# A change to a kernel

A Trainium2 kernel in raw Bass. Each change is traced through the code before it is run; then its result is given, and at the end why.

## The inputs

From the reference program:

~~~python
kernel_name = 'mk_xattn_seq_d2_seqx_r4_9bab84'
~~~

The reference program's inputs, by name, type and shape:

~~~text
x: float32 [8, 256, 256]
ctx_768: float32 [8, 77, 192]
mask_BxS2_if1: int32 [8, 77]
L0_xattn_ln1_g: float32 [4, 256]
L0_xattn_ln1_b: float32 [4, 256]
L0_xattn_w_qkv: float32 [4, 256, 3072]
L0_xattn_w_sa_o: float32 [4, 1024, 256]
L0_xattn_b_sa_o: float32 [4, 256]
L0_xattn_ln2_g: float32 [4, 256]
L0_xattn_ln2_b: float32 [4, 256]
L0_xattn_w_q: float32 [4, 256, 1024]
L0_xattn_w_kv: float32 [4, 192, 2048]
L0_xattn_w_ca_o: float32 [4, 1024, 256]
L0_xattn_b_ca_o: float32 [4, 256]
L0_xattn_ln3_g: float32 [4, 256]
L0_xattn_ln3_b: float32 [4, 256]
L0_xattn_w_ff1: float32 [4, 256, 1024]
L0_xattn_b_ff1: float32 [4, 1024]
L0_xattn_w_ff2: float32 [4, 1024, 256]
L0_xattn_b_ff2: float32 [4, 256]
L1_xattn_Wq: float32 [256, 2048]
L1_xattn_Wk: float32 [192, 2048]
L1_xattn_Wv: float32 [192, 2048]
L1_xattn_Wo: float32 [2048, 256]
L1_xattn_gamma: float32 [256]
L1_xattn_beta: float32 [256]
~~~

## The kernel

This version passes the check below. Parts that the changes do not touch are left out, as marked.

~~~python
from contextlib import ExitStack
import concourse.bass as bass
from concourse import mybir
F32 = mybir.dt.float32
F32R = mybir.dt.float32r
I32 = mybir.dt.int32
ALU = mybir.AluOpType
ACT = mybir.ActivationFunctionType
AX = mybir.AxisListType
P = 128
L = 4
B = 8
S = 256
C = 256
H = 16
D = 64
KC = 77
KP = 78
HF = 8
EPS = 1e-5
SCALE = D ** -0.5
SCALE_F = 256 ** -0.5
NPAIR = H // 2
CH = 1024
NA_LOW, NB, NC, NA_HIGH = 4, 8, 4, 4
PER_LAYER = NA_LOW + NB + NC + NA_HIGH
NSTREAM = NA_HIGH + L * PER_LAYER
NCHUNK = NSTREAM + 12
CW = B * KP
QK_USES = NPAIR * B
LAYER_USES = 2 * QK_USES + B
A_V = {0: (0, 1), 1: (1, 0), 2: (1, 1), 3: (2, None), 5: (3, None), 7: (0, 0)}
A_VNTH = {0: 1, 1: 2, 2: 3, 3: 4, 5: 6, 7: 7}
# ... lines 34 to 42 stand in the diff
LOW_ORDER = [0, 2, 3, 1]
LOW_HI = ({0: (0, 1), 5: (6, 7)}, {})
LOW_HI_END = ({1: (2, 3), 3: (4, 5)}, {0: (2, 3), 2: (4, 5), 4: (6, 7)})
# ... lines 46 to 50 left out
def build(nc, x, ctx_t, mask, wts, par, rows, rows_f, out):
    with ExitStack() as ctx:
        def sb(name, shape, dt=F32):
            return ctx.enter_context(nc.sbuf_tensor(name, shape, dt))
        def sem(name):
            return ctx.enter_context(nc.semaphore(name))
        w0h, w0l = sb("w0h", [P, 8 * CH], F32R), sb("w0l", [P, 8 * CH], F32R)
        w1h, w1l = sb("w1h", [P, 8 * CH], F32R), sb("w1l", [P, 8 * CH], F32R)
        staged = sb("staged", [P, CH])
# ... lines 60 to 62 left out
        hTh, hTl = sb("hTh", [P, 2, S], F32R), sb("hTl", [P, 2, S], F32R)
# ... lines 64 to 66 left out
        qkh, qkl = sb("qkh", [P, 2, 512], F32R), sb("qkl", [P, 2, 512], F32R)
# ... lines 68 to 72 left out
        cTh, cTl = sb("cTh", [P, 2, CW], F32R), sb("cTl", [P, 2, CW], F32R)
        kbk = sb("kbk", [P, 2, 4 * KP], F32R)
# ... lines 75 to 93 left out
        pv = [ctx.enter_context(nc.psum_tensor(f"pv{i}", [P, 512], F32)) for i in range(2)]
        pj = ctx.enter_context(nc.psum_tensor("pj", [P, 512], F32))
        po = ctx.enter_context(nc.psum_tensor("po", [P, 512], F32))
        def f(ap):
            return ap.bitcast(F32)
# ... lines 99 to 104 stand in the diff
        stg_in = sem("stg_in")
        w_hi = sem("w_hi")
        w_lo = sem("w_lo")
# ... lines 108 to 119 left out
        pj_hi = sem("pj_hi")
        pj_free = sem("pj_free")
        v_full = sem("v_full")
        v_hi = sem("v_hi")
        v_free = sem("v_free")
        ctx_in = sem("ctx_in")
        ctx_b = sem("ctx_b")
# ... lines 127 to 134 left out
        a_pv = sem("a_pv")
# ... lines 136 to 141 left out
        b_sc = sem("b_sc")
# ... lines 143 to 191 left out
        GIVEN = 1
# ... lines 193 to 195 left out
        def mm3(pe, o, w, m, start, stop, lint=False):
            (wh, wl), (mh, ml) = w, m
            pe.matmul(o, wh, mh, start=start, stop=False, skip_group_check=lint)
            pe.matmul(o, wh, ml, start=False, stop=False, skip_group_check=lint)
            return pe.matmul(o, wl, mh, start=False, stop=stop, skip_group_check=lint)
        def mm2_rest(pe, o, w, m, stop, rest):
            (wh, wl), (mh, ml) = w, m
            pe.matmul(o, wh, mh, start=False, stop=False)
            if rest == "moving":
                return pe.matmul(o, wl, mh, start=False, stop=stop)
            return pe.matmul(o, wh, ml, start=False, stop=stop)
        def cols(pair, a, b):
            return pair[0][:, a:b], pair[1][:, a:b]
        W0, W1 = (w0h, w0l), (w1h, w1l)
        def following(b, mode):
            return 0 if mode == "last" else b + 1
        class At:
            def __init__(self, eng, l, b, ln_stage):
                keep = (lambda v: v if isinstance(v, int) else eng.snap(v))
                self.b, self.l = b, l
                self.past = l * QK_USES
                self.own = self.past + QK_USES
                self.t = keep(l * B + b)
                self.heads = keep(self.t * H)
                self.pairs = keep(self.t * NPAIR)
                base, each = ((1, NPAIR), (QK_USES + 1, NPAIR), (2 * QK_USES, 1))[ln_stage]
                self.uses = keep(l * LAYER_USES + b * each + base)
                self.lns = keep(l * 24 + b + ln_stage * 8)
                self.biases = keep(l * 24 + 8 * ln_stage + b)
                if ln_stage == 0:
# ... lines 226 to 233 stand in the diff
            if isinstance(b, int):
                return xres[:, b, :, :]
            return xres[:, bass.ds(b, 1), :, :].rearrange("p o q c -> p (o q) c")
        vb = pv[1]
# ... lines 238 to 251 left out
        def ln_apply(dve, b, n):
            dve.wait_ge(ln_rs, n + 1)
            dve.wait_ge(ln_hT, n + GIVEN)
# ... lines 255 to 258 left out
        def ln_turn(pe, use, n, bank=pj, full=pj_full, free=pj_free):
            pe.wait_ge(ln_nm, n + 1)
            pe.wait_ge(free, use - 1 + GIVEN)
            for c in range(2):
                for q in range(2):
                    last = pe.transpose(bank[:, c * S + q * P:c * S + (q + 1) * P],
                                        norm[:, q, c * P:(c + 1) * P], ident[:, :])
            last.then_inc(full, 1)
        def ln_raw(dve, st, use, bank=pj, full=pj_full, hi=pj_hi, free=pj_free):
            dve.wait_ge(full, use)
            gb = pk[:, (st - 1) * 4:st * 4] if st else pn[:, :]
            for c in range(2):
                dve.tensor_scalar(htr[:, c, :], bank[:, c * S:(c + 1) * S], gb[:, c:c + 1],
                                  gb[:, 2 + c:3 + c], ALU.mult, ALU.add).then_inc((hi, free)[c], 1)
        def ln_raw_act(act, st, use):
            act.wait_ge(v_full, use)
            gb = pk[:, (st - 1) * 4:st * 4] if st else pn[:, :]
            for c in range(2):
                act.activation(htr[:, c, :], vb[:, c * S:(c + 1) * S], ACT.Identity, bias=gb[:, 2 + c:3 + c],
                               scale=gb[:, c:c + 1]).then_inc((v_hi, v_free)[c], 1)
        def ln_hi(act, use, free=pj_free):
            act.wait_ge(free, use + GIVEN)
            act.activation(hTh[:, :, :], htr[:, :, :], ACT.Copy).then_inc(ln_hh, 1)
# ... lines 282 to 286 left out
        def split_half(pool, reg, dst, before, i):
            n, half_ = before + i // 2, i % 2
            if half_ == 0:
                pool.wait_ge(stg_in, (n - 2) * 16)
            src = staged[:, half_ * 512:(half_ + 1) * 512]
            if isinstance(dst, int):
                hi, lo = (w[:, dst + half_ * 512:dst + half_ * 512 + 512] for w in reg)
            else:
                hi, lo = (w[:, bass.ds(dst + half_ * 512, 512)] for w in reg)
            pool.tensor_tensor(hi, src, ones[:, :].to_broadcast([P, 512]), ALU.mult).then_inc(w_hi, 1)
            pool.wait_ge(w_hi, n * 2 + half_ + 1)
            last = pool.tensor_tensor(lo, src, f(hi), ALU.subtract)
            if half_:
                last.then_inc(w_lo, 1)
        def split_piece(pool, reg, dst, before, i):
            n, half_ = before + i // 4, i // 2 % 2
            src = staged[:, half_ * 512:(half_ + 1) * 512]
            if isinstance(dst, int):
                hi, lo = (w[:, dst + half_ * 512:dst + half_ * 512 + 512] for w in reg)
            else:
                hi, lo = (w[:, bass.ds(dst + half_ * 512, 512)] for w in reg)
            if i % 2 == 0:
                if half_ == 0:
                    pool.wait_ge(stg_in, (n - 2) * 16)
                pool.tensor_tensor(hi, src, ones[:, :].to_broadcast([P, 512]), ALU.mult).then_inc(w_hi, 1)
                return
# ... lines 313 to 318 stand in the diff
            return staged[:, i % 2 * 512:i % 2 * 512 + 512], cols(W0, at, at + 512)
        def low_hi(act, l, i):
            src, (hi, lo) = low_half(i)
            if i % 2 == 0:
                act.wait_ge(stg_in, (l * PER_LAYER + NA_HIGH + i // 2 - 2) * 16)
            act.activation(hi, src, ACT.Copy).then_inc(w_hi, 1)
        def low_lo(pool, l, i):
            src, (hi, lo) = low_half(i)
            pool.wait_ge(w_hi, (l * PER_LAYER + NA_HIGH) * 2 + i + 1)
            last = pool.tensor_tensor(lo, src, f(hi), ALU.subtract)
            if i % 2:
                last.then_inc(w_lo, 1)
        def a_qk_pe(pe, i, use, ln):
            pe.wait_ge(pj_free, use - 1 + GIVEN)
            pe.wait_ge(ln_hT, ln + GIVEN)
            at = QK_AT[i // 2] + (i % 2) * 512
# ... lines 335 to 368 left out
        def a_v_act(act, v, use):
            hi, lo, src = v_parts(v)
            act.wait_ge(v_full, use)
            act.activation(hi, src, ACT.Copy).then_inc(v_hi, 1)
        def a_v_dve(dve, v, use):
            hi, lo, src = v_parts(v)
            dve.wait_ge(v_hi, use)
            dve.tensor_tensor(lo, src, f(hi), ALU.subtract).then_inc(v_free, 1)
        def a_slot_pe(pe, a, s, mode, b0=None, c1=None):
            new, old = mode != "tail", (lambda k: s - k >= 0 or mode != "first")
            at = lambda k: old(k) and (new or s - k < 0)
# ... lines 380 to 407 left out
            if new:
                pe.wait_ge(pj_free, a.uses + s + GIVEN)
# ... lines 410 to 424 left out
            if new and s == A_LN:
                ln_turn(pe, a.vuses + A_LN_USE, a.lns + 1, vb, v_full, v_free)
            if mode == "last" and s == 7:
# ... lines 428 to 439 stand in the diff
            if at(2):
                p = (s - 2) % NPAIR
                pe.wait_ge(a_ol, a.pairs + (s - 2) + 1)
                if p == 4 and mode == "first":
                    pe.wait_ge(w_lo, a.l * PER_LAYER + NA_HIGH + 4)
# ... lines 445 to 448 left out
                for q in range(2):
                    qs = slice(q * P, (q + 1) * P)
                    w = O_AT + p * 256
                    last = mm3(pe, po[:, q * C:(q + 1) * C], (oth[:, p % 2, qs], otl[:, p % 2, qs]),
                               cols(W0, w, w + 256), p == 0 and q == 0, p == NPAIR - 1, lint=True)
# ... lines 454 to 461 stand in the diff
            new, old = mode != "tail", (lambda k: s - k >= 0 or mode != "first")
            at = lambda k: old(k) and (new or s - k < 0)
            N = lambda k, j: a.heads + (s - k) * 2 + j + 1
            def hi(j):
                act.wait_ge(a_tp, N(1, j))
                if old(2):
                    act.wait_ge(a_pv, N(2, j))
                elif a.l:
                    act.wait_ge(c_f2, a.past)
                act.activation(pth[:, j, :], pt[j][:, :], ACT.Copy).then_inc(a_ph, 1)
            def halves_meet(k, j):
                act.wait_ge(a_pv, N(k, j))
                src, dst = (slice(D, P), slice(0, D)) if j == 0 else (slice(0, D), slice(D, P))
                act.activation(part[dst, :], pv[0][src, j * S:(j + 1) * S], ACT.Copy).then_inc(a_pc, 1)
# ... lines 476 to 499 left out
            if mode == "first":
                for i in LOW_HI[a.l > 0].get(s, ()):
# ... lines 502 to 515 stand in the diff
                exp(1)
            if new and s in A_V and not (s == 7 and mode == "last"):
# ... lines 518 to 526 stand in the diff
                for i in LOW_HI_END[a.l > 0].get(s, ()):
                    low_hi(act, a.l, i)
        def a_slot_dve(dve, a, s, mode, b, b0=None):
            new, old = mode != "tail", (lambda k: s - k >= 0 or mode != "first")
            at = lambda k: old(k) and (new or s - k < 0)
# ... lines 532 to 539 left out
            def lo(j):
                dve.wait_ge(a_ph, N(1, j))
                dve.tensor_tensor(ptl[:, j, :], pt[j][:, :], f(pth[:, j, :]), ALU.subtract).then_inc(a_pl, 1)
            def add(k, j):
                p = (s - k) % NPAIR
                dve.wait_ge(a_pc, N(k, j))
                if j == 0 and old(k + 2):
                    dve.wait_ge(a_ol, a.pairs + (s - k) - 1)
# ... lines 548 to 576 left out
            if new and s == 3:
                ln_apply(dve, following(b, mode), a.lns + 1)
            if at(1):
# ... lines 580 to 594 stand in the diff
            dve.wait_ge(full, count)
            dve.wait_ge(xb, xbs)
# ... lines 597 to 609 left out
        def a_slot_pool(pool, a, s, mode, b, l):
            new, old = mode != "tail", (lambda k: s - k >= 0 or mode != "first")
            at = lambda k: old(k) and (new or s - k < 0)
# ... lines 613 to 618 left out
            if new:
# ... lines 620 to 627 left out
                if s == 5:
                    if mode == "first":
                        pool.wait_ge(par_in, a.l * 32 + 32)
                    pool.wait_ge(ln_nm, a.lns + 1)
# ... lines 632 to 643 left out
            if mode == "first":
                for i in LOW_LO_END[l > 0].get(s, ()):
                    low_lo(pool, l, i)
# ... lines 647 to 687 stand in the diff
            w = BV + i * 512
            mm3(pe, vb[0:KC, 0:256], (ch[:, 0, :], cl[:, 0, :]), cols(W1, w, w + 256), True, False)
            last = mm2_rest(pe, vb[0:KC, 0:256], (ch[:, 1, :], None), cols(W1, w + 256, w + 512), True,
                            "stationary")
            last.then_inc(v_full, 1)
        def b_v_act(act, i, use):
            act.wait_ge(v_full, use)
            act.activation(vhl[0:KC, i % 2, 0, :, 0:D], vb[0:KC, 0:256].rearrange("p (h d) -> p h d", h=4),
                           ACT.Copy).then_inc(v_hi, 1)
        def b_v_dve(dve, i, use):
            dve.wait_ge(v_hi, use)
            dve.tensor_tensor(vhl[0:KC, i % 2, 0, :, D:2 * D],
                              vb[0:KC, 0:256].rearrange("p (h d) -> p h d", h=4),
                              f(vhl[0:KC, i % 2, 0, :, 0:D]), ALU.subtract).then_inc(v_free, 1)
# ... lines 702 to 716 left out
        def b_scores_pe(pe, a, p, mode):
            old = lambda k: p - k >= 0 or mode != "first"
# ... lines 719 to 724 stand in the diff
                pe.wait_ge(a_ex, a.own * 2 - 1 + p)
            for q in range(2):
                qs = slice(q * P, (q + 1) * P)
                last = mm3(pe, sc[m][:, q * 2 * KP:(q + 1) * 2 * KP], (qkh[:, m, qs], qkl[:, m, qs]),
                           (kbk[:, m, 0:2 * KP], kbk[:, m, 2 * KP:4 * KP]), True, True)
            last.then_inc(b_sc, 1)
        def b_out_pe(pe, a, p, mode):
            new, old = mode != "tail", (lambda k: p - k >= 0 or mode != "first")
            N = lambda k: a.pairs + (p - k) + 1
            if old(3) and (new or p - 3 < 0):
# ... lines 735 to 741 stand in the diff
                    pe.wait_ge(a_ot, a.own * 2)
                for j in range(2):
                    v = vhl[0:KC, (pp // 2) % 2, 0, (pp % 2) * 2 + j, :]
# ... lines 745 to 748 left out
        def b_proj_pe(pe, a, p, mode):
            new, old = mode != "tail", (lambda k: p - k >= 0 or mode != "first")
            N = lambda k: a.pairs + (p - k) + 1
            if old(5) and (new or p - 5 < 0):
                pp = (p - 5) % NPAIR
# ... lines 754 to 758 left out
                for q in range(2):
                    qs = slice(q * P, (q + 1) * P)
                    w = BO + pp * 256
                    last = mm3(pe, po[:, q * C:(q + 1) * C], (oth[:, pp % 2, qs], otl[:, pp % 2, qs]),
                               cols(W1, w, w + 256), pp == 0 and q == 0, pp == NPAIR - 1, lint=True)
                last.then_inc(b_op, 1)
        def b_slot_pe(pe, a, p, mode, b):
# ... lines 766 to 778 stand in the diff
            N = lambda k: a.pairs + (p - k) + 1
            m = p % 2
# ... lines 781 to 792 left out
        def b_slot_act(act, a, p, mode):
            new, old = mode != "tail", (lambda k: p - k >= 0 or mode != "first")
            N = lambda k: a.pairs + (p - k) + 1
            if old(2) and (new or p - 2 < 0):
                m = p % 2
                act.wait_ge(b_tp, N(2))
                if old(4):
                    act.wait_ge(b_pv, N(4))
                else:
                    act.wait_ge(a_pv, a.own * 2)
                act.activation(pth[0:KC, m, :], pt[m][0:KC, :], ACT.Copy).then_inc(b_ph, 1)
# ... lines 804 to 812 stand in the diff
                    act.wait_ge(b_ot, a.pairs2 + (p - 4) * 2 + 2)
                for j in range(2):
                    src, dst = (slice(D, P), slice(0, D)) if j == 0 else (slice(0, D), slice(D, P))
                    last = act.activation(part[dst, :], pv[0][src, j * S:(j + 1) * S], ACT.Copy)
                last.then_inc(b_pc, 1)
            if new:
                b_exp_act(act, a, p, mode)
            if new and p % 2 == 0:
                if old(3):
# ... lines 822 to 828 stand in the diff
            dve.reciprocal(rsum[:, n, :], psums[:, n, :]).then_inc(b_rc, 1)
        def b_top_dve(dve, a, p):
            m = p % 2
            dve.wait_ge(b_sc, a.pairs + p + 1)
            dve.tensor_reduce(nmax[:, m, :], sc[m][:, 0:4 * KP].rearrange("p (g k) -> p g k", g=4)[:, :, 0:KC],
                              AX.X, ALU.max, negate=True).then_inc(b_mx, 1)
        def b_slot_dve(dve, a, p, mode, b):
            new, old = mode != "tail", (lambda k: p - k >= 0 or mode != "first")
            N = lambda k: a.pairs + (p - k) + 1
            m = p % 2
# ... lines 839 to 845 stand in the diff
                dve.wait_ge(b_ph, N(2))
                dve.tensor_tensor(ptl[0:KC, m, :], pt[m][0:KC, :], f(pth[0:KC, m, :]), ALU.subtract)\
                    .then_inc(b_pl, 1)
# ... lines 849 to 855 stand in the diff
                n = (p - 3) % 2
                dve.wait_ge(b_pc, N(3))
                if old(5):
                    dve.wait_ge(b_ol, N(5))
                else:
                    dve.wait_ge(a_ol, a.own - 4 + p)
                for j in range(2):
                    r = slice(D * j, D * j + D)
                    dve.tensor_tensor(otr[r, n, :], pv[0][r, j * S:(j + 1) * S], part[r, :], ALU.add)\
                        .then_inc(b_ot, 1)
            if new:
                if p == 1:
                    ln_stats(dve, following(b, mode), a.lns + 1)
# ... lines 869 to 875 stand in the diff
                last = dve.tensor_copy(dst, f(src[:, :, b * KP:(b + 1) * KP]) if isinstance(b, int)
                                       else f(src[:, :, bass.ds(b * KP, KP)]))
            last.then_inc(ctx_b, 1)
        def b_slot_pool(pool, a, p, mode, b, l):
            new, old = mode != "tail", (lambda k: p - k >= 0 or mode != "first")
            N = lambda k: a.pairs + (p - k) + 1
            if old(1) and (new or p - 1 < 0):
                n = (p - 1) % 2
                pool.wait_ge(b_rc, N(1))
                v = prob[:, n, 0:4 * KC].rearrange("p (g k) -> p g k", g=4)
                pool.tensor_tensor(v, v, rsum[:, n, :].unsqueeze(2).to_broadcast([P, 4, KC]), ALU.mult)\
                    .then_inc(b_nm, 1)
            if old(4) and (new or p - 4 < 0):
                if old(6):
                    pool.wait_ge(b_op, N(6))
                else:
# ... lines 892 to 899 stand in the diff
                pool.wait_ge(ln_nm, a.lns + 1)
                add_bias(pool, b, 1)
# ... lines 902 to 905 left out
        def c_slot_pe(pe, a, m, mode, b0=None):
# ... lines 907 to 926 left out
            if new:
                pe.wait_ge(ln_hT, a.lns + 1 + GIVEN)
# ... lines 929 to 943 left out
            if b0:
                b_proj_pe(pe, b0, m, "tail")
# ... lines 946 to 951 stand in the diff
                ln_hi(act, a.uses + 1)
            if m >= 4 or mode != "first":
                act.wait_ge(c_gw, N(4))
            else:
# ... lines 956 to 961 stand in the diff
            N = lambda k: a.pairs + (m - k) + 1
            dve.wait_ge(c_gl, N(0))
# ... lines 964 to 977 left out
        def c_slot_dve(dve, a, m, mode, b):
            if m == 3 and mode != "first":
                residual(dve, c_f2, a.pairs, c_xr, b - 1, a.biases, pv[0])
            if mode != "tail":
                if m == 7:
                    ln_lo(dve, a.lns + 1)
                c_copy_dve(dve, a, m, mode)
                c_norm_dve(dve, a, m, mode, b)
        def c_rest_pool(pool, a, m):
            N = lambda k: a.pairs + (m - k) + 1
            pool.wait_ge(c_gh, N(0))
            pool.tensor_tensor(g_lo[m % 4], g_raw[m % 4], f(g_hi[m % 4]), ALU.subtract).then_inc(c_gw, 1)
        def c_slot_pool(pool, a, m, mode, b):
            if m == 2:
                ln_rstd(pool, a.lns + 1)
            c_rest_pool(pool, a, m)
# ... lines 994 to 1005 stand in the diff
                return At(eng, l, b, stage)
            a = at(0)
            for i in range(begin, 8):
                slot(a, i, "first", 0)
            with eng.Fori(1, B - 1) as b:
                a = at(b)
                for i in range(8):
                    slot(a, i, "steady", b)
            a = at(B - 1)
            for i in range(8):
                slot(a, i, "last", B - 1)
# ... lines 1017 to 1060 left out
        def product_dst(u):
            base = 4096 * (u // 8) + (u % 8) * 512
# ... lines 1063 to 1312 left out
        def final_pool(pool):
            def slot(t, b4, k, mode):
# ... lines 1315 to 1326 left out
        def _(sp):
            sp.sem_inc(out_done, 16)
            xin = x.rearrange("b (q p) c -> p b q c", p=P)
            sp.dma_start(xres[:, 0:1, :, :], xin[:, 0:1, :, :]).then_inc(x_in, 16)
            sp.dma_start(staged[:, :], wts[0, :, :]).then_inc(stg_in, 16)
            sp.dma_start(landed[:, 4 * CH:5 * CH], wts[1, :, :]).then_inc(first_in[0], 16)
            for e, raw in enumerate((ctx_raw0, ctx_raw1)):
                sp.dma_start(raw, ctx_t[e, :, :]).then_inc(ctx_in, 16)
            sp.dma_start(landed[:, 5 * CH:6 * CH], wts[2, :, :]).then_inc(first_in[1], 16)
            sp.dma_start(landed[:, 3 * CH:4 * CH], wts[3, :, :]).then_inc(first_in[2], 16)
            sp.dma_start(xres[:, 1:2, :, :], xin[:, 1:2, :, :]).then_inc(x_next, 16)
# ... lines 1338 to 1347 stand in the diff
            pe.wait_ge(setup_g, 2)
            ln_turn(pe, 1, 0, vb, v_full, v_free)
            pe.wait_ge(w_lo, 1)
            a_qk_pe(pe, 0, 1, 1)
            pe.wait_ge(w_lo, 2)
            a_v_pe(pe, A_V[7], 2, 1)
            for l in range(L):
                need = {2: 1, 3: 2, 5: 3}
                def a_slot(a, s, mode, b):
                    if mode == "first" and s == 1 and l == 0:
                        pe.wait_ge(w_lo, 3)
                    if mode == "first" and s in need:
                        pe.wait_ge(w_lo, l * PER_LAYER + NA_HIGH + need[s])
                    a_slot_pe(pe, a, s, mode, None, At(pe, l - 1, B, 2) if l and s == 0 and mode == "first" else None)
                batches(pe, 0, l, a_slot)
                a, b0 = At(pe, l, B, 0), At(pe, l, 0, 1)
# ... lines 1364 to 1375 stand in the diff
                    a_qk_pe(pe, 0, a.uses + 1, a.lns + 1)
                c_slot_pe(pe, a, 1, "tail")
                if l + 1 < L:
                    a_v_pe(pe, A_V[7], a.vuses, a.lns + 1)
                else:
# ... lines 1381 to 1384 left out
        def _(act):
# ... lines 1386 to 1395 left out
            for k in (1, 2, 3):
                act.wait_ge(first_in[k - 1], 16)
                if k == 1:
                    act.wait_ge(w_hi, 2)
                act.activation(first_dst(k)[0], landing[(None, 6, 7, 0)[k]], ACT.Copy).then_inc(w_hi, 2)
# ... lines 1401 to 1403 left out
            act.activation(cTh[64:P, 1, :], f(cTl[64:P, 1, :]), ACT.Copy).then_inc(setup_g, 1)
            for l in range(L):
# ... lines 1406 to 1408 left out
                params(l)
                batches(act, 0, l, lambda a, s, mode, b: a_slot_act(act, a, s, mode))
# ... lines 1411 to 1422 stand in the diff
                    a_qk_act(act, 0, a.uses + 1)
                    a_v_act(act, A_V[7], a.vuses)
# ... lines 1425 to 1427 left out
        def _(dve):
            dve.sem_inc(pj_free, GIVEN)
            dve.sem_inc(v_free, GIVEN)
            dve.sem_inc(ln_hT, GIVEN)
# ... lines 1432 to 1434 left out
            dve.memset(f(kbk[:, :, :]), 0.0).then_inc(setup_v, 1)
# ... lines 1436 to 1438 left out
            dve.wait_ge(stg_in, 16)
            hi, lo = first_dst(0)
            dve.tensor_copy(hi, staged[:, :]).then_inc(w_hi, 2)
            ln_apply(dve, 0, 0)
            dve.wait_ge(w_hi, 2)
            dve.tensor_tensor(lo, staged[:, :], f(hi), ALU.subtract).then_inc(w_lo, 1)
# ... lines 1445 to 1447 left out
            dve.wait_ge(w_hi, 4)
            dve.tensor_tensor(first_dst(1)[1], landing[6], f(first_dst(1)[0]), ALU.subtract).then_inc(w_lo, 1)
            a_qk_dve(dve, 0, 1)
            for l in range(L):
                batches(dve, 0, l, lambda a, s, mode, b: a_slot_dve(dve, a, s, mode, b))
                a, b0 = At(dve, l, B, 0), At(dve, l, 0, 1)
                a_slot_dve(dve, a, 0, "tail", B, b0)
# ... lines 1455 to 1461 stand in the diff
                    for i in ((), (0,), (1, 2))[m]:
                        c_copy_dve(dve, c0, i, "first")
                    c_norm_dve(dve, c0, m, "first", 0)
# ... lines 1465 to 1471 stand in the diff
                else:
                    c_slot_dve(dve, a, 3, "tail", B)
# ... lines 1474 to 1476 left out
        def _(pool):
# ... lines 1478 to 1490 left out
            pool.wait_ge(w_lo, 2)
            for k in (2, 3):
                pool.wait_ge(w_hi, 2 * k + 2)
                hi, lo = first_dst(k)
                pool.tensor_tensor(lo, landing[(None, 6, 7, 0)[k]], f(hi), ALU.subtract).then_inc(w_lo, 1)
            for l in range(L):
# ... lines 1497 to 1503 stand in the diff
                    for i in ((), (0,), (1, 2), (3,))[m]:
# ... lines 1505 to 1511 stand in the diff
    import numpy as np
    def tiles(w, n):
# ... lines 1514 to 1583 left out
~~~

## The check

Each version is built for the chip and then run in the instruction-level simulator with its race detector on. The run must end, and the outputs must be finite and agree with the reference within bounds. A version can fail by a data race, a semaphore race, a deadlock, NaN or inf, wrong values, a read of memory that it has not written, or a refusal by the build. The simulator fills memory that was never written with NaN and refuses most reads of bytes that still belong to an earlier tile. The race detector takes semaphore waits and drains, with what follows from them, as order. Queue order serves between TensorE's matmuls and transposes, except in the row-tile case below; on another engine it does not order a compute instruction's write after an earlier compute instruction's read, whatever the distance. It also counts as data races, when nothing orders them, two engines on one PSUM bank and 32-partition quadrant, reads included; two matmuls from different row tiles of one tiling mode into one bank and quadrant; and two Pool instructions in which different Q7 cores both read or both write the same 16 partitions, the cores being counted from each operand's start partition. A wait on an engine's compute instruction covers its earlier compute instructions. Most reads of SBUF or PSUM bytes last written under another tensor's name are refused, padding included.

## Change 1, to the kernel above

~~~diff
--- before.py
+++ after.py
@@ -34,9 +34,24 @@
 A_LN, A_LN_USE = 4, 5
 A_V_DONE = [1, 3, 4, 6]
 A_VUSES = 7
-B_VUSES = 5
-B_V_OF = [1, 2, 3, 5]
-LAYER_VUSES = (A_VUSES + B_VUSES) * B
+K_NEAR = 3
+K_REST = {(0, 1): 2, (0, 3): 3, (0, 7): 1, (1, 1): 4, (1, 3): 5, (1, 7): 6, (2, 1): 7}
+def b_bank_uses():
+    n, of = 2, {("k", 0): 1}
+    for b in range(B):
+        for p in range(NPAIR):
+            if p % 2 == 0:
+                of["v", b, p // 2] = n
+                n += 1
+            if (b, p) in K_REST:
+                of["k", K_REST[b, p]] = n
+                n += 1
+            if p == 5:
+                of["ln", b] = n
+                n += 1
+    return of, n - 1
+B_USE_OF, B_VUSES = b_bank_uses()
+LAYER_VUSES = A_VUSES * B + B_VUSES
 O_AT = 0
 QK_AT = [4 * CH, 6 * CH, 7 * CH, 3 * CH]
 V_AT = [5 * CH, 5 * CH + 512, 2 * CH, 2 * CH + 512]
@@ -99,6 +114,9 @@
         x_in = sem("x_in")
         par_in = sem("par_in")
         pn_in = sem("pn_in")
+        k_near = sem("k_near")
+        k_rest = sem("k_rest")
+        k_in = [[sem(f"k_in{m}{j}") for j in range(2)] for m in range(2)]
         x_next = sem("x_next")
         x_rest = sem("x_rest")
         first_in = [sem(f"first_in{i}") for i in range(3)]
@@ -226,8 +244,7 @@
                     self.vuses = keep(l * LAYER_VUSES + b * A_VUSES + 2)
                 if ln_stage == 1:
                     self.pairs2 = keep(self.t * H)
-                    self.vuses = keep(l * LAYER_VUSES + A_VUSES * B + b * B_VUSES + 1)
-                    self.contexts = keep(l * B + b)
+                    self.vuses = l * LAYER_VUSES + A_VUSES * B + 1
                 if ln_stage == 2:
                     self.vuses = keep(l * LAYER_VUSES + LAYER_VUSES + 2)
         def xs(b):
@@ -313,6 +330,20 @@
             pool.wait_ge(w_hi, n * 2 + half_ + 1)
             last = pool.tensor_tensor(lo, src, f(hi), ALU.subtract)
             if half_:
+                last.then_inc(w_lo, 1)
+        def high_half(i):
+            at = 4 * CH + i * 512
+            return staged[:, i % 2 * 512:i % 2 * 512 + 512], cols(W0, at, at + 512)
+        def high_hi(act, l, i):
+            src, (hi, lo) = high_half(i)
+            if i % 2 == 0:
+                act.wait_ge(stg_in, (l * PER_LAYER + PER_LAYER + i // 2 - 2) * 16)
+            act.activation(hi, src, ACT.Copy).then_inc(w_hi, 1)
+        def high_lo(pool, l, i):
+            src, (hi, lo) = high_half(i)
+            pool.wait_ge(w_hi, (l * PER_LAYER + PER_LAYER) * 2 + i + 1)
+            last = pool.tensor_tensor(lo, src, f(hi), ALU.subtract)
+            if i % 2:
                 last.then_inc(w_lo, 1)
         def low_half(i):
             at = LOW_ORDER[i // 2] * CH + i % 2 * 512
@@ -428,12 +459,12 @@
                 pe.wait_ge(w_lo, a.l * PER_LAYER + NA_HIGH + NA_LOW + NB)
                 if a.l == 0:
                     pe.wait_ge(setup_g, 5)
-                b_qk_pe(pe, 0, a.uses + NPAIR, a.lns + 2, 0)
+                b_qk_pe(pe, 0, a.uses + NPAIR, a.lns + 2, True)
             elif new:
                 a_qk_pe(pe, (s + 1) % NPAIR, a.uses + s + 1, a.lns + (2 if s == 7 else 1))
             if b0:
                 b_scores_pe(pe, b0, 0, "first")
-                b_qk_pe(pe, 1, b0.uses + 1, b0.lns + 1, 0)
+                b_qk_pe(pe, 1, b0.uses + 1, b0.lns + 1, True)
             if at(1):
                 turn(1)
                 out_of(1, 0)
@@ -454,8 +485,10 @@
                 last.then_inc(a_op, 1)
             if new and s in A_V and not (s == 7 and mode == "last"):
                 a_v_pe(pe, A_V[s], a.vuses + A_VNTH[s], a.lns + (2 if s == 7 else 1))
+            if mode == "last" and s == 7:
+                k_rest_pe(pe, 0, a.vuses + A_VNTH[7])
             if b0:
-                b_v_pe(pe, 0, b0.vuses + B_V_OF[0], 0)
+                b_v_pe(pe, 0, b0.vuses + B_USE_OF["v", 0, 0], 0)
             if at(1):
                 out_of(1, 1)
         def a_slot_act(act, a, s, mode, b0=None):
@@ -502,14 +535,14 @@
                     low_hi(act, a.l, i)
             if mode == "last" and s == 7:
                 act.wait_ge(a_sc, a.heads + 2 * s)
-                b_qk_act(act, 0, a.uses + NPAIR)
+                b_qk_act(act, 0, a.uses + NPAIR, True)
             elif new:
                 if old(1):
                     act.wait_ge(a_sc, a.heads + 2 * s)
                 a_qk_act(act, (s + 1) % NPAIR, a.uses + s + 1)
             if b0:
                 act.wait_ge(a_sc, a.heads)
-                b_qk_act(act, 1, b0.uses + 1)
+                b_qk_act(act, 1, b0.uses + 1, True)
             if new and s == 6:
                 ln_hi(act, a.vuses + A_LN_USE, v_free)
             if new:
@@ -518,9 +551,12 @@
                 if old(2):
                     act.wait_ge(a_pv, N(2, 1))
                 a_v_act(act, A_V[s], a.vuses + A_VNTH[s])
+            if mode == "last" and s == 7:
+                act.wait_ge(a_pv, N(2, 1))
+                k_rest_act(act, 0, a.vuses + A_VNTH[7])
             if b0:
                 act.wait_ge(a_pv, a.heads - 4)
-                b_v_act(act, 0, b0.vuses + B_V_OF[0])
+                b_v_act(act, 0, b0.vuses + B_USE_OF["v", 0, 0])
             if at(1):
                 halves_meet(1, 1)
             if mode == "first":
@@ -580,15 +616,17 @@
                 lo(1)
                 add(1, 0)
             if mode == "last" and s == 7:
-                b_qk_dve(dve, 0, a.uses + NPAIR)
+                b_qk_dve(dve, 0, a.uses + NPAIR, True)
             elif new:
                 a_qk_dve(dve, (s + 1) % NPAIR, a.uses + s + 1)
             if b0:
-                b_qk_dve(dve, 1, b0.uses + 1)
+                b_qk_dve(dve, 1, b0.uses + 1, True)
             if new:
                 inverse(1)
             if new and s in A_V and not (s == 7 and mode == "last"):
                 a_v_dve(dve, A_V[s], a.vuses + A_VNTH[s])
+            if mode == "last" and s == 7:
+                k_rest_dve(dve, 0, a.vuses + A_VNTH[7])
             if at(1):
                 add(1, 1)
         def residual(dve, full, count, done, b, xbs, bank=po):
@@ -647,41 +685,62 @@
                 for i in A_PIECES_FIRST_END.get(s, ()):
                     split_piece(pool, W1, b * CH, l * PER_LAYER + b + NA_HIGH + NA_LOW, i)
         BQ, BK, BV, BO = 0, 2 * CH, 4 * CH, 6 * CH
-        def ctxs(t, e, b, n):
-            if isinstance(b, int):
-                return t[:, e, b * KP:b * KP + n]
-            return t[:, e, bass.ds(b * KP, n)]
+        KN = K_NEAR * KP
+        def k_store(p):
+            reg, at = ((w0h, 4 * CH + p * 2 * CW) if p < 3 else (w0l, 4 * CH + (p - 3) * 2 * CW) if p < 6
+                       else ((w1h, w1l)[p - 6], BK))
+            return reg[:, at:at + 2 * CW].rearrange("p (t n) -> p t n", t=2)
         cbh = qkh[:, :, S:S + KP]
         cbl = qkl[:, :, S:S + KP]
-        def b_qk_pe(pe, i, use, ln, ctx_b):
+        def k_product(pe, o, p, a, b):
+            w = BK + p * 256
+            mm3(pe, o, cols(W1, w, w + P), (cTh[:, 0, a:b], cTl[:, 0, a:b]), True, False)
+            return mm2_rest(pe, o, cols(W1, w + P, w + 2 * P), (cTh[:, 1, a:b], None), True, "moving")
+        def b_qk_pe(pe, i, use, ln, near):
             pe.wait_ge(pj_free, use - 1 + GIVEN)
             pe.wait_ge(ln_hT, ln + GIVEN)
+            if near:
+                k_product(pe, pj[:, S:S + KN], i, 0, KN)
             for c in range(2):
                 w = BQ + i * 256 + c * P
-                mm3(pe, pj[:, 0:S], cols(W1, w, w + P), (hTh[:, c, :], hTl[:, c, :]), c == 0, c == 1)
-            w = BK + i * 256
-            mm3(pe, pj[:, S:S + KP], cols(W1, w, w + P),
-                (ctxs(cTh, 0, ctx_b, KP), ctxs(cTl, 0, ctx_b, KP)), True, False)
-            last = mm2_rest(pe, pj[:, S:S + KP], cols(W1, w + P, w + 2 * P), (ctxs(cTh, 1, ctx_b, KP), None),
-                            True, "moving")
+                last = mm3(pe, pj[:, 0:S], cols(W1, w, w + P), (hTh[:, c, :], hTl[:, c, :]), c == 0, c == 1)
             last.then_inc(pj_full, 1)
-        def b_qk_act(act, i, use):
+        def b_qk_act(act, i, use, near):
             act.wait_ge(pj_full, use)
+            if near:
+                act.activation(k_store(i)[:, 0, 0:KN], pj[:, S:S + KN], ACT.Copy)
+            act.activation(qkh[:, i % 2, 0:S], pj[:, 0:S], ACT.Copy, scale=SCALE).then_inc(pj_hi, 1)
+        def b_qk_dve(dve, i, use, near):
+            dve.wait_ge(pj_hi, use)
+            if near:
+                dve.tensor_tensor(k_store(i)[:, 1, 0:KN], pj[:, S:S + KN], f(k_store(i)[:, 0, 0:KN]),
+                                  ALU.subtract).then_inc(k_near, 1)
             m = i % 2
-            act.activation(qkh[:, m, 0:S], pj[:, 0:S], ACT.Copy, scale=SCALE)
+            dve.scalar_tensor_tensor(qkl[:, m, 0:S], pj[:, 0:S], SCALE, f(qkh[:, m, 0:S]), ALU.mult, ALU.subtract)\
+                .then_inc(pj_free, 1)
+        def k_rest_pe(pe, i, use):
+            pe.wait_ge(v_free, use - 1 + GIVEN)
+            k_product(pe, vb[:, 0:CW - KN], i, KN, CW).then_inc(v_full, 1)
+        def k_rest_act(act, i, use):
+            act.wait_ge(v_full, use)
+            act.activation(k_store(i)[:, 0, KN:CW], vb[:, 0:CW - KN], ACT.Copy).then_inc(v_hi, 1)
+        def k_rest_dve(dve, i, use):
+            dve.wait_ge(v_hi, use)
+            dve.tensor_tensor(k_store(i)[:, 1, KN:CW], vb[:, 0:CW - KN], f(k_store(i)[:, 0, KN:CW]),
+                              ALU.subtract)
+            dve.sem_inc(k_rest, 1)
+        def k_fetch(sp, l, b, p):
+            n, m = (l * B + b) * NPAIR + p, p % 2
+            if b == 0:
+                sp.wait_ge(k_near, l * NPAIR + p + 1)
+            if b == K_NEAR and p == 0:
+                sp.wait_ge(k_rest, (l + 1) * NPAIR)
+            if n >= 2:
+                sp.wait_ge(b_sc, n - 1)
             for j in range(2):
                 r = slice(D * j, D * j + D)
-                last = act.activation(kbk[r, m, j * KP:(j + 1) * KP], pj[r, S:S + KP], ACT.Copy)
-            last.then_inc(pj_hi, 1)
-        def b_qk_dve(dve, i, use):
-            dve.wait_ge(pj_hi, use)
-            m = i % 2
-            dve.scalar_tensor_tensor(qkl[:, m, 0:S], pj[:, 0:S], SCALE, f(qkh[:, m, 0:S]), ALU.mult, ALU.subtract)
-            for j in range(2):
-                r = slice(D * j, D * j + D)
-                last = dve.tensor_tensor(kbk[r, m, 2 * KP + j * KP:2 * KP + (j + 1) * KP],
-                                         pj[r, S:S + KP], f(kbk[r, m, j * KP:(j + 1) * KP]), ALU.subtract)
-            last.then_inc(pj_free, 1)
+                sp.dma_start(f(kbk[r, m, :]).rearrange("p (t n) -> p t n", t=2)[:, :, j * KP:(j + 1) * KP],
+                             f(k_store(p)[r, :, b * KP:(b + 1) * KP])).then_inc(k_in[m][j], 16)
         def b_v_pe(pe, i, use, b):
             ch, cl = (t[:, :, b * KP:b * KP + KC] for t in (cTh, cTl))
             pe.wait_ge(v_free, use - 1 + GIVEN)
@@ -719,6 +778,8 @@
             N = lambda k: a.pairs + (p - k) + 1
             m = p % 2
             pe.wait_ge(pj_free, a.uses + p + GIVEN)
+            for j in range(2):
+                pe.wait_ge(k_in[m][j], 16 * ((a.pairs + p) // 2 + 1))
             if old(2):
                 pe.wait_ge(b_ex, N(2))
             else:
@@ -735,7 +796,7 @@
                 pp = (p - 3) % NPAIR
                 m = pp % 2
                 pe.wait_ge(b_pl, N(3))
-                pe.wait_ge(v_free, a.vuses + B_V_OF[pp // 2] - (B_VUSES if p < 3 else 0) + GIVEN)
+                pe.wait_ge(v_free, a.vuses + B_USE_OF["v", a.b - (p < 3), pp // 2] + GIVEN)
                 if old(4):
                     pe.wait_ge(b_ot, a.pairs2 + (p - 4) * 2 + 2)
                 else:
@@ -766,13 +827,16 @@
             b_turn_pe(pe, a, p, mode)
             nxt = p == 7
             if not (nxt and mode == "last"):
-                b_qk_pe(pe, (p + 1) % NPAIR, a.uses + p + 1, a.lns + (2 if nxt else 1), b + 1 if nxt else b)
+                b_qk_pe(pe, (p + 1) % NPAIR, a.uses + p + 1, a.lns + (2 if nxt else 1), b == 0 and not nxt)
             b_scores_pe(pe, a, p, mode)
             b_out_pe(pe, a, p, mode)
             if p % 2 == 0:
-                b_v_pe(pe, p // 2, a.vuses + B_V_OF[p // 2], b)
+                b_v_pe(pe, p // 2, a.vuses + B_USE_OF["v", b, p // 2], b)
+            if (b, p) in K_REST:
+                k = K_REST[b, p]
+                k_rest_pe(pe, k, a.vuses + B_USE_OF["k", k])
             if p == 5:
-                ln_turn(pe, a.vuses + 4, a.lns + 1, vb, v_full, v_free)
+                ln_turn(pe, a.vuses + B_USE_OF["ln", b], a.lns + 1, vb, v_full, v_free)
             b_proj_pe(pe, a, p, mode)
         def b_exp_act(act, a, p, mode):
             old = lambda k: p - k >= 0 or mode != "first"
@@ -804,9 +868,9 @@
             if new:
                 if not (p == 7 and mode == "last"):
                     act.wait_ge(b_sc, a.pairs + p)
-                    b_qk_act(act, (p + 1) % NPAIR, a.uses + p + 1)
+                    b_qk_act(act, (p + 1) % NPAIR, a.uses + p + 1, a.b == 0 and p < 7)
                 if p == 6:
-                    ln_hi(act, a.vuses + 4, v_free)
+                    ln_hi(act, a.vuses + B_USE_OF["ln", a.b], v_free)
             if old(3) and (new or p - 3 < 0):
                 act.wait_ge(b_pv, N(3))
                 if old(4):
@@ -822,7 +886,10 @@
                     act.wait_ge(b_pv, N(3))
                 else:
                     act.wait_ge(a_pv, a.own * 2)
-                b_v_act(act, p // 2, a.vuses + B_V_OF[p // 2])
+                b_v_act(act, p // 2, a.vuses + B_USE_OF["v", a.b, p // 2])
+            if new and (a.b, p) in K_REST:
+                k = K_REST[a.b, p]
+                k_rest_act(act, k, a.vuses + B_USE_OF["k", k])
         def b_inverse_dve(dve, a, p):
             n = p % 2
             dve.wait_ge(b_ex, a.pairs + p + 1)
@@ -839,7 +906,11 @@
             if old(1) and (new or p - 1 < 0) and not (mode == "first" and p == 1):
                 b_inverse_dve(dve, a, p - 1)
             if new and p % 2 == 1:
-                b_v_dve(dve, p // 2, a.vuses + B_V_OF[p // 2])
+                b_v_dve(dve, p // 2, a.vuses + B_USE_OF["v", b, p // 2])
+            before = (b, p - 1) if p else (b - 1, 7)
+            if new and before in K_REST:
+                k = K_REST[before]
+                k_rest_dve(dve, k, a.vuses + B_USE_OF["k", k])
             if p == 5 and mode != "first":
                 residual(dve, b_op, a.pairs, b_xr, b - 1, a.biases)
             if old(2) and (new or p - 2 < 0):
@@ -849,7 +920,7 @@
             if new:
                 b_top_dve(dve, a, p)
                 if not (p == 7 and mode == "last"):
-                    b_qk_dve(dve, (p + 1) % NPAIR, a.uses + p + 1)
+                    b_qk_dve(dve, (p + 1) % NPAIR, a.uses + p + 1, b == 0 and p < 7)
                 if p == 6:
                     ln_lo(dve, a.lns + 1)
             if old(3) and (new or p - 3 < 0):
@@ -869,7 +940,7 @@
                 if p == 3:
                     ln_apply(dve, following(b, mode), a.lns + 1)
                 if p == 5:
-                    ln_raw(dve, 2 if mode == "last" else 1, a.vuses + 4, vb, v_full, v_hi, v_free)
+                    ln_raw(dve, 2 if mode == "last" else 1, a.vuses + B_USE_OF["ln", b], vb, v_full, v_hi, v_free)
         def context_to_fixed(dve, b, free, value):
             dve.wait_ge(free, value)
             for src, dst in ((cTh, cbh), (cTl, cbl)):
@@ -892,8 +963,8 @@
                     pool.wait_ge(a_op, a.own - 5 + p)
                 pair_hi(pool, b_ot, a.pairs2 + (p - 4) * 2 + 2, b_oh, p % 2)
                 pair_lo(pool, b_oh, b_ol, N(4), p % 2)
-            if new and p in (1, 4):
-                split_half(pool, W0, b * CH, l * PER_LAYER + b + NA_HIGH + NA_LOW + NB, p // 4)
+            if new and p == 1:
+                split_half(pool, W0, b // 2 * CH, l * PER_LAYER + b // 2 + NA_HIGH + NA_LOW + NB, b % 2)
             if new and p == 2:
                 ln_rstd(pool, a.lns + 1)
             if new and p == 5:
@@ -946,6 +1017,7 @@
             if new and m == 4:
                 ln_turn(pe, a.uses + 1, a.lns + 1)
         def c_slot_act(act, a, m, mode):
+            new = mode != "tail"
             N = lambda k: a.pairs + (m - k) + 1
             act.wait_ge(c_f1, N(0))
             if m == 7:
@@ -956,6 +1028,8 @@
                 act.wait_ge(b_tp, a.own - 1 + m // 2)
             act.activation(g_raw[m % 4], f1[m % 4][:, 0:S], ACT.Gelu, bias=pk[:, 8 + m:9 + m])\
                 .then_inc(c_gl, 1)
+            if new and m == (6 if mode == "first" else 1):
+                high_hi(act, a.l, a.b)
             if mode == "last" and a.l + 1 < L and m in (5, 6):
                 low_hi(act, a.l + 1, m - 5)
         def c_copy_dve(dve, a, m, mode):
@@ -994,12 +1068,14 @@
             if m == 5:
                 pool.wait_ge(ln_nm, a.lns + 1)
                 add_bias(pool, b, 2)
+            if m == (6 if mode == "first" else 1):
+                high_lo(pool, a.l, b)
             if mode == "last" and a.l + 1 < L and m >= 6:
                 low_lo(pool, a.l + 1, m - 6)
-        def b_batches(eng, l, slot, begin):
+        def b_batches(eng, stage, l, slot, begin):
             for b in range(B):
-                a = At(eng, l, b, 1)
-                for p in range(0 if b else begin, NPAIR):
+                a = At(eng, l, b, stage)
+                for p in range(0 if b else begin, 8):
                     slot(a, p, "first" if b == 0 else "last" if b == B - 1 else "steady", b)
         def batches(eng, stage, l, slot, begin=0):
             def at(b):
@@ -1338,10 +1414,22 @@
             sp.wait_ge(w_lo, 1)
             sp.dma_start(staged[:, :], wts[NA_HIGH, :, :]).then_inc(stg_in, 16)
             sp.dma_start(xres[:, 2:B, :, :], xin[:, 2:B, :, :]).then_inc(x_rest, 16)
-            with sp.Fori(NA_HIGH + 1, NSTREAM) as k:
-                sp.wait_ge(w_lo, k)
-                sp.dma_start(staged[:, :], wts[bass.ds(k, 1), :, :].rearrange("o p n -> p (o n)"))\
-                    .then_inc(stg_in, 16)
+            def stage(a, b):
+                with sp.Fori(a, b) as k:
+                    sp.wait_ge(w_lo, k)
+                    sp.dma_start(staged[:, :], wts[bass.ds(k, 1), :, :].rearrange("o p n -> p (o n)"))\
+                        .then_inc(stg_in, 16)
+            for l in range(L):
+                base = l * PER_LAYER + NA_HIGH
+                stage(base + 1, base + 13)
+                for b in range(B):
+                    for p in range(NPAIR):
+                        k_fetch(sp, l, b, p)
+                        if b % 2 and p == 6:
+                            k = base + 13 + b // 2
+                            sp.wait_ge(w_lo, k)
+                            sp.dma_start(staged[:, :], wts[k, :, :]).then_inc(stg_in, 16)
+                stage(base + 17, min(base + 21, NSTREAM))
             final_sync(sp)
         @block.tensor
         def _(pe):
@@ -1364,12 +1452,12 @@
                 a_slot_pe(pe, a, 0, "tail", b0)
                 b_slot_pe(pe, b0, 1, "first", 0)
                 a_slot_pe(pe, a, 1, "tail")
-                b_batches(pe, l, lambda a, p, mode, b: b_slot_pe(pe, a, p, mode, b), 2)
+                b_batches(pe, 1, l, lambda a, p, mode, b: b_slot_pe(pe, a, p, mode, b), 2)
                 a, c0 = At(pe, l, B, 1), At(pe, l, 0, 2)
                 pe.wait_ge(w_lo, (l + 1) * PER_LAYER + NA_HIGH)
                 for m in range(5):
                     c_slot_pe(pe, c0, m, "first", a)
-                batches(pe, 2, l, lambda a, m, mode, b: c_slot_pe(pe, a, m, mode), 5)
+                b_batches(pe, 2, l, lambda a, m, mode, b: c_slot_pe(pe, a, m, mode), 5)
                 a = At(pe, l, B, 2)
                 c_slot_pe(pe, a, 0, "tail")
                 if l + 1 < L:
@@ -1411,12 +1499,12 @@
                 act.dma_start(pn[:, :], par[l + 1, :, 0:4]).then_inc(pn_in, 16)
                 a, b0 = At(act, l, B, 0), At(act, l, 0, 1)
                 a_slot_act(act, a, 0, "tail", b0)
-                b_batches(act, l, lambda a, p, mode, b: b_slot_act(act, a, p, mode), 1)
+                b_batches(act, 1, l, lambda a, p, mode, b: b_slot_act(act, a, p, mode), 1)
                 a, c0 = At(act, l, B, 1), At(act, l, 0, 2)
                 for m in range(3):
                     b_slot_act(act, a, m, "tail")
                     c_slot_act(act, c0, m, "first")
-                batches(act, 2, l, lambda a, m, mode, b: c_slot_act(act, a, m, mode), 3)
+                b_batches(act, 2, l, lambda a, m, mode, b: c_slot_act(act, a, m, mode), 3)
                 act.activation(warm[:, :], eps[:, :], ACT.Exp)
                 if l + 1 < L:
                     a = At(act, l, B, 2)
@@ -1455,7 +1543,7 @@
                 for p in (1, 2):
                     b_slot_dve(dve, b0, p, "first", 0)
                 a_slot_dve(dve, a, 2, "tail", B)
-                b_batches(dve, l, lambda a, p, mode, b: b_slot_dve(dve, a, p, mode, b), 3)
+                b_batches(dve, 1, l, lambda a, p, mode, b: b_slot_dve(dve, a, p, mode, b), 3)
                 a, c0 = At(dve, l, B, 1), At(dve, l, 0, 2)
                 for m in range(3):
                     b_slot_dve(dve, a, m, "tail", B)
@@ -1465,7 +1553,7 @@
                 for m in (3, 4):
                     c_slot_dve(dve, c0, m, "first", 0)
                 b_slot_dve(dve, a, 5, "tail", B)
-                batches(dve, 2, l, lambda a, m, mode, b: c_slot_dve(dve, a, m, mode, b), 5)
+                b_batches(dve, 2, l, lambda a, m, mode, b: c_slot_dve(dve, a, m, mode, b), 5)
                 a = At(dve, l, B, 2)
                 if l + 1 < L:
                     a_qk_dve(dve, 0, a.uses + 1)
@@ -1497,7 +1585,7 @@
                 batches(pool, 0, l, lambda a, s, mode, b: a_slot_pool(pool, a, s, mode, b, l))
                 a, b0 = At(pool, l, B, 0), At(pool, l, 0, 1)
                 a_slot_pool(pool, a, 0, "tail", B, l)
-                b_batches(pool, l, lambda a, p, mode, b: b_slot_pool(pool, a, p, mode, b, l), 0)
+                b_batches(pool, 1, l, lambda a, p, mode, b: b_slot_pool(pool, a, p, mode, b, l), 0)
                 a, c0 = At(pool, l, B, 1), At(pool, l, 0, 2)
                 for m in range(4):
                     b_slot_pool(pool, a, m, "tail", B, l)
@@ -1505,7 +1593,7 @@
                         c_rest_pool(pool, c0, i)
                     if m == 2:
                         ln_rstd(pool, c0.lns + 1)
-                batches(pool, 2, l, lambda a, m, mode, b: c_slot_pool(pool, a, m, mode, b), 4)
+                b_batches(pool, 2, l, lambda a, m, mode, b: c_slot_pool(pool, a, m, mode, b), 4)
             barrier(pool, 1)
             final_pool(pool)
 def _chunks(v):
~~~

### Trace

1. Hunks, in order.
- Constants: `b_bank_uses`, `B_USE_OF`, `B_VUSES`, `LAYER_VUSES` renumber the uses of bank `vb` (`pv[1]`).
- Semaphores: `k_near`, `k_rest` and four `k_in` are added.
- `At`: `vuses` of stage 1 becomes one base per layer.
- `high_half`, `high_hi`, `high_lo`: W0 columns 4*CH on, `staged`, `w_hi`, `w_lo`.
- A slots (PE, ACT, DVE): `b_qk_*` gets `near`; at "last" s == 7 `k_rest_*` for pair 0 is added on `vb`.
- `k_store`, `k_product`, `b_qk_*`, `k_rest_*`, `k_fetch`: the keys go into W0/W1 and come to `kbk` by DMA.
- B slots: waits on `k_in`, new use numbers, `K_REST` calls.
- Pool in B: one `split_half` per batch instead of two.
- C slots: `high_hi`/`high_lo`, once per batch.
- `b_batches` takes a stage; the C batches are unrolled.
- `sp`: staging loops interleaved with `k_fetch`.

2. Use numbers of `vb`. `of["k", 0]` = 1 and n starts at 2. Batch 0 gives v0 = 2, k2 = 3, v1 = 4, k3 = 5, v2 = 6, ln = 7, v3 = 8, k1 = 9. In total 1 + 8*5 + 7 = 48, so LAYER_VUSES = 56 + 48 = 104. For l = 0 stage 1 has `vuses` = 57, so k0 is use 58 and v(0,0) is use 59. From the A side, b = 7: `a.vuses` = 49 + 2 = 51, plus `A_VNTH[7]` = 7, is 58. The two agree. The last B use is 57 + 48 = 105, and stage 2 gives 104 + 2 = 106. The numbers run on without a gap.

3. Does PE issue them in that order? `b_slot_pe` does v, then the K_REST call, then ln at p == 5, as the generator does. The numbering is settled.

4. Space and banks. `pj[:, S:S + KN]` is 256 + 234 = 490 columns, below 512. `vb[:, 0:CW - KN]` is 390 columns. The key product is complete before the query group's start flag clears written-bits; the PSUM page says that flag clears bits, not data, so the key data remain for ACT.

5. Does `k_store` overwrite weights still in use? Pairs 0-2 take 3*1248 = 3744 columns from 4096 in w0h, and 3-5 the same in w0l. These held the A weights; the last A projection is i = 7 at s = 6, and ACT writes only after `pj_full` of the later B projection. Pairs 6 and 7 take columns 2048-3295 of w1h and w1l. Near part 6, written for (0, 5), covers 2048-2281 and 2672-2905, the weights of pairs 0, 2 and 3. Their rests are at A's end, (0,1) and (0,3), earlier on PE. Rest 6 at (1,7) covers 2282-2671 and 2906-3295, pairs 0-4; rests 1 and 4 were at (0,7) and (1,1). The placement holds.

6. Who hands `vb` back after a key rest? `k_rest_pe` waits `v_free` for use - 1 + GIVEN and increments `v_full`. `k_rest_act` increments `v_hi`. `k_rest_dve` runs:
`dve.tensor_tensor(k_store(i)[:, 1, KN:CW], vb[...], ..., ALU.subtract)` and then `dve.sem_inc(k_rest, 1)`.
There is no `then_inc(v_free, 1)`. Every other use ends with one: `a_v_dve`, `b_v_dve`, `ln_raw` with c == 1, `ln_raw_act`.

7. Counts for l = 0. GIVEN adds 1. Uses 1 to 57 add 57, so `v_free` = 58. `k_rest_pe(pe, 0, 58)` waits for 57 + 1 = 58 and passes. The value remains 58 after DVE finishes the pair. Next `a_slot_pe(pe, a, 0, "tail", b0)` calls `b_v_pe(pe, 0, 59, 0)`, which waits for 58 + 1 = 59. Only a later use of `vb` could add one, and PE is the engine that starts each use. PE stops there for good, and ACT's `v_full` wait for 59 with it.

8. Can a left-out line supply the missing increment? In the passing code every wait that starts a use is on use - 1 + GIVEN with one increment per use, so the hidden lines supply none for a use that did not exist. The count stays one short.

9. The `k_rest` increment itself is a separate `sem_inc` behind the subtraction. The PSUM page warns that a sequencer increment on a trailing instruction is no completion signal for the engine. The first wait on it is `k_fetch` at b == 3, far beyond the stop in step 7, so that exposure is not met first.

10. `kbk` fetches before the stop. `k_fetch(0,0,0)` waits `k_near` ≥ 1, an increment attached to DVE's subtraction, itself behind `pj_hi` and so behind ACT's high part. The `kbk` memset is an earlier DVE instruction, covered by the same wait. Each DMA has its own `k_in[m][j]`. With n ≥ 2, `b_sc` ≥ n - 1 covers the old reader. Nothing there is unordered.

11. Weight stream. Chunk n completes `w_lo` = n + 1. B now splits chunks 16-19 for l = 0 (one half per batch), leaving `w_lo` = 20. The high chunks 20-23 are split in the C slots. Yet PE keeps
`pe.wait_ge(w_lo, (l + 1) * PER_LAYER + NA_HIGH)`, which is 24, before its first C slot.
`high_hi` in `c_slot_act` stands behind `act.wait_ge(c_f1, N(0))` and needs PE's C products. `high_lo` needs `w_hi` from it. Before the change B split eight chunks and reached 24. This is a second cycle, also certain, and later than that of step 7.

12. `sp`: after chunk 16 it enters `k_fetch`; at (1, 6) it waits for `w_lo` ≥ 17, given by Pool at b = 1, p = 1. This order has no cycle of its own.

13. Weighing. On every schedule PE stops at the `v_free` wait for 59 in layer 0's first A tail slot; the `w_lo` wait for 24 would stop it again before C. The new accesses before that point are ordered and in bounds. The loosely signalled `k_rest` is only met afterwards. The forecast is a hang.

Verdict before the run: it deadlocks (chance of passing: 2 in 100).

### Result

The version deadlocked.

~~~text
DeadlockException: Deadlock detected!
simulate(): machine quiescent with 39 timeline(s) still parked — deadlock:
  core 0 I-25058: parked on SemWait { wait: SyncWait { sync_type: semaphore, id: 131, ant_name: Some("v_full"), wait_mode: sem_ge_imm, wait_value: Some(59), wait_reg: None }, receive_overhead_ns: 8 }
  core 0 I-2834: parked on SemWait { wait: SyncWait { sync_type: semaphore, id: 133, ant_name: Some("v_free"), wait_mode: sem_ge_imm, wait_value: Some(59), wait_reg: None }, receive_overhead_ns: 29 }
  core 0 I-33712: parked on SemWait { wait: SyncWait { sync_type: semaphore, id: 145, ant_name: Some("a_pc"), wait_mode: sem_ge_imm, wait_value: Some(128), wait_reg: None }, receive_overhead_ns: 7 }
[cut]
~~~

## Trying a fix

Step 7 found it: I-2834 waits for `v_free` 59, I-33712 for `a_pc` 128; I-25058 waits for `v_full` 59. `k_rest_dve` must return `vb`. Step 11's 24 needs 20 before C, 24 before next-layer weights; step 9's `k_rest` needs completion first. The message is cut.

~~~diff
--- before.py
+++ after.py
@@ -728,5 +728,6 @@
             dve.wait_ge(v_hi, use)
             dve.tensor_tensor(k_store(i)[:, 1, KN:CW], vb[:, 0:CW - KN], f(k_store(i)[:, 0, KN:CW]),
-                              ALU.subtract)
+                              ALU.subtract).then_inc(v_free, 1)
+            dve.wait_ge(v_free, use + GIVEN)
             dve.sem_inc(k_rest, 1)
         def k_fetch(sp, l, b, p):
@@ -1455,5 +1456,5 @@
                 b_batches(pe, 1, l, lambda a, p, mode, b: b_slot_pe(pe, a, p, mode, b), 2)
                 a, c0 = At(pe, l, B, 1), At(pe, l, 0, 2)
-                pe.wait_ge(w_lo, (l + 1) * PER_LAYER + NA_HIGH)
+                pe.wait_ge(w_lo, (l + 1) * PER_LAYER)
                 for m in range(5):
                     c_slot_pe(pe, c0, m, "first", a)
@@ -1461,4 +1462,5 @@
                 a = At(pe, l, B, 2)
                 c_slot_pe(pe, a, 0, "tail")
+                pe.wait_ge(w_lo, (l + 1) * PER_LAYER + NA_HIGH)
                 if l + 1 < L:
                     a_qk_pe(pe, 0, a.uses + 1, a.lns + 1)
~~~

Each key rest now adds one to `v_free`, so use 59 can start, and DVE signals `k_rest` only after its subtraction. PE enters C at 20, when the four C chunks are split, and waits for 24 after it, before `a_qk_pe` reads the high chunks. Those eight halves need only earlier C slots, so the moved wait should close no cycle. The risk is a race or wrong value in C or the key fetches, hidden until now. A pass is likelier than not. Chance of passing: 75 in 100.

The patched version passed the check.

The run confirms that all three edits together pass; it was not run on a chip, and no hunk was tested alone. The patch cures both waits and keeps the change. It orders slightly more than is needed: DVE waits for each rest's own subtraction, where a wait on `v_free` in `k_fetch` would do, and PE waits for 84 in the last layer too. "need only earlier C slots" is false: `high_hi` also waits for `stg_in`.

## Why change 1 failed

The rule comes from the code's own count: every use of `vb` adds one to `v_free`, because the next use starts with `pe.wait_ge(v_free, use - 1 + GIVEN)`. Before the change this held, since no key rest used the bank.

The second rule is that a wait must not count increments that can come only after it has passed. Before the change B split all eight chunks, so the total before C was reached.

A chip would hang too: every instruction left that raises `v_free` stands behind a wait that itself needs PE to pass this one.

The trace in hindsight. The forecast was right. Steps 6 and 7 decided it, and the message bears them out. Step 8 leaned on left-out lines, arguing from the passing code's count; the parked wait settles that no hidden line supplies the increment in time.

Step 11 named a second fault, which the failing run never reached. The patched version passes with that wait lowered and a later one added, but no run had the `v_free` increment alone. The wait on `k_rest` of step 9 was not reached either, although DVE, parked later at `a_pc` 128, had already passed the first `sem_inc`. The patched version keeps that `sem_inc`, behind a wait for the subtraction's own increment.

To carry over. When a change adds a use of a shared bank to a numbered hand-over, check that it adds to each hand-over semaphore exactly what the waits of the next use count on, whichever engine adds it. When weight work moves to a later phase, recount each wait on its total that stands before that phase.
